# A change to a kernel

A Trainium2 kernel in raw Bass. Each change is traced through the code before it is run; then its result is given, and at the end why.

## The inputs

The reference program's inputs, by name, type and shape:

~~~text
L0_attn_x: float32 [8, 256, 128]
L0_attn_Wqkv: float32 [128, 384]
L0_attn_bqkv: float32 [384]
L0_attn_Wout: float32 [128, 128]
L0_attn_bout: float32 [128]
L0_ffn_gate_w: float32 [128, 16]
L0_ffn_gate_b: float32 [16]
L0_ffn_shared_wg: float32 [128, 64]
L0_ffn_shared_wu: float32 [128, 64]
L0_ffn_shared_wd: float32 [64, 128]
L0_ffn_experts_wg: float32 [16, 128, 64]
L0_ffn_experts_wu: float32 [16, 128, 64]
L0_ffn_experts_wd: float32 [16, 64, 128]
~~~

## The kernel

This version passes the check below. Parts that the changes do not touch are left out, as marked.

~~~python
import numpy as np
import concourse.bass as bass
from concourse import mybir
from contextlib import ExitStack
B, T, C, H, D = 8, 256, 128, 16, 8
E, I, TOPK = 16, 64, 2
P = 128
GB = 2
G = B // GB
GT = GB * T
NTB = GT // P
NT = G * NTB
SB = T // P
NQ = 4
QB = H // NQ
NBLK = B * QB
LEAD = 4
NX = E + 1
PRODUCTS = ((0, 0), (1, 0), (2, 0), (0, 1), (1, 1), (0, 2))
RUNS = (((0, 3, 0), (3, 2, 0), (5, 1, 0)), ((0, 3, 0), (3, 2, 1), (5, 1, 2)))
WRITES = sum(len(runs) for runs in RUNS)
TERMS = len(PRODUCTS)
PARTS = 3
KROWS = TERMS * D
MROW = 2 * KROWS
MROWS = 2 * PARTS
KALL = MROW + MROWS
SCALE = float(D) ** -0.5
EPS = 1e-5
QT = 4
QUADS = 12
TILES = QT * QUADS
SLOTS = TILES * P
RING = 3
ZERO = 387
OUTS = 3
FIRST, LAST = -LEAD, NBLK + 1
FIRST_SHARED, FIRST_SPARSE = 0, 46
XRING = 7
XW = C + 1
PICKED = 8
SCRATCH_ORDER = ((0, 2), (1, 0), (0, 1), (1, 1), (0, 0), (1, 2))
SPLIT_STAGES = 5
PART_STAGES = (1, 3, 4)
SPLIT_BLOCK = {
    (1, 0, 0): -3, (1, 1, 0): -2, (1, 0, 1): 2, (1, 1, 1): 2,
    (2, 0, 0): 5, (2, 1, 0): 5, (2, 0, 1): 10, (2, 1, 1): 10,
    (3, 0, 0): 14, (3, 1, 0): 15, (3, 0, 1): 17, (3, 1, 1): 18,
}
RESIDUAL_BLOCK = {11: 0, 12: 1, 13: 2, 16: 3}
SCRATCH_BLOCK = {2: -1, 3: 4, 4: 7, 5: 12, 6: 16, 7: 19}
ROUTE_STAGES = 12
PLACE_STAGES = 7
ROUTE_STEP = -14
PLACE_STEP = -5
SORTED_LEAD, STORED_LAG = 5, 12
SCATTER_BLOCK = -1
SCATTERS = 4
GATHER_BLOCK = 20
GATHERS = 4
BETWEEN = 4
GATHER_TILES = tuple(range(NT - NTB, NT)) + tuple(range(NT - NTB))
def gather_order():
    order = []
    for n in range(NT + BETWEEN):
        if n < NT:
            order.append((n, 0))
        if n >= BETWEEN:
            order.append((n - BETWEEN, 1))
    return order
def sparse_step(j):
    return FIRST_SPARSE + (5 * j) // 2
def plan():
    at = {}
    def put(kind, n, blk, i):
        at.setdefault((blk, i), []).append((kind, n))
    put("RANK", 0, (PLACE_STEP - 2) // 4, (PLACE_STEP - 2) % 4)
    for g in range(G):
        step = 4 * FIRST_SHARED + 4 * g
        put("U", g, step // 4, step % 4)
        put("H", g, (step + 3) // 4, (step + 3) % 4)
    for h in range(2 * B):
        put("M", h, (8 * h - 6) // 4, (8 * h - 6) % 4)
    for g, blk in ((1, 0), (2, 8), (3, 16)):
        put("V", g, blk, 3)
    for g, blk in ((1, -4), (2, 2), (3, 12)):
        put("Q0", g, blk, 0)
        put("Q1", g, blk, 2)
        put("K0", g, blk + 1, 0)
        put("K1", g, blk + 1, 2)
    for j in range(QUADS):
        step = sparse_step(j)
        for kind, late in (("T", 0), ("U", 2), ("H", 7), ("D", 10)):
            put(kind, G + j, (step + late) // 4, (step + late) % 4)
    for b in range(B):
        blk = QB * (b + 1)
        put("T1", b, blk + 1, 0)
        if b < B - 1:
            put("T2", b, blk + 1, 2)
        if (b < B - 2 and b % GB == 1) or b == B - 2:
            put("O1", b, blk + 2, 1)
    return at
PROLOGUE = (("X", 0), ("Q0", 0), ("Q1", 0), ("K0", 0), ("K1", 0), ("X", 1), ("X", 2), ("X", 3), ("GATE", 0),
            ("V", 0))
EPILOGUE = (("T2", B - 1), ("O1", B - 1))
PLAN = plan()
def items(blk, i):
    return PLAN.get((blk, i), [])
def items_before(blk, i):
    return PLAN.get((blk - 1, NQ - 1) if i == 0 else (blk, i - 1), [])
def steps():
    return [(blk, i) for blk in range(FIRST, LAST + 1) for i in range(NQ)]
def ring_uses():
    listed = list(PROLOGUE) + [what for at in steps() for what in items(*at)] + list(EPILOGUE)
    return {what: k for k, what in enumerate(listed)}
def last_projection(b):
    return b - 1 if b % GB == 0 else b - 2
def projected_tiles(b):
    first = 0 if b < B - 2 else SB * (b % GB)
    return first, SB * (b % GB + 1)
def layer_kernel(nc, x, wqk, wv, bias, wout, bout, gate_w, gate_b, wgu, wd,
                 cos, sin, ident, identb, iota, steps128, earlier, before, tileno, kones, out):
    f32, bf16, u32, i32 = mybir.dt.float32, mybir.dt.bfloat16, mybir.dt.uint32, mybir.dt.int32
    ALU = mybir.AluOpType
    ACT = mybir.ActivationFunctionType
    AX = mybir.AxisListType
    F_USE = ring_uses()
    q_dram = nc.dram_tensor("q_parts", [B, 4, NQ, KROWS, T], bf16).ap()
    k_dram = nc.dram_tensor("k_parts", [B, 4, NQ, KROWS, T], bf16).ap()
    xs_dram = nc.dram_tensor("x_sorted", [SLOTS, XW], f32).ap()
    ys_dram = nc.dram_tensor("y_sorted", [SLOTS, C], f32).ap()
    ctx = ExitStack()
    with ctx:
        def sb(name, shape, dt=f32):
            return ctx.enter_context(nc.sbuf_tensor(name, shape, dt))
        def ps(name):
            return ctx.enter_context(nc.psum_tensor(name, [P, 512], f32))
        def sem(name):
            return ctx.enter_context(nc.semaphore(name))
# ... lines 140 to 143 left out
        ones_sb = sb("ones_sb", [P, P], bf16)
# ... lines 145 to 148 left out
        bias_sb = sb("bias_sb", [P, 5])
        bout_sb = sb("bout_sb", [P, C])
        gateb_sb = sb("gateb_sb", [1, NT, E])
        one_row = sb("one_row", [1, P])
# ... lines 153 to 160 left out
        veps, std, rstd = sb("veps", [P, G, NTB]), sb("std", [P, G, NTB]), sb("rstd", [P, G, NTB])
        shift = sb("shift", [P, G, NTB])
        xw = sb("xw", [P, G, NTB, XW])
        resid = sb("resid", [P, G, NTB, C])
        xT = sb("xT", [P, G, GT])
        rope = sb("rope", [P, 2, 2, GT])
        rest = sb("rest", [P, 2, GT])
        parts = sb("parts", [P, 2, PARTS, GT], bf16)
        q_hat = sb("q_hat", [P, 2, H // 2, T], bf16)
# ... lines 170 to 186 left out
        mask = sb("mask", [P, NT + 1, E], bf16)
# ... lines 188 to 195 left out
        slot_of = sb("slot_of", [P, NT, TOPK], u32)
        xs = sb("xs", [P, XRING, QT, XW])
# ... lines 198 to 205 left out
        PV, F = ps("PV"), [ps("Fa"), ps("Fb"), ps("Fc")]
# ... lines 207 to 209 left out
        consts_ready, ys_zeroed, hat_zeroed, vx_const, wd_zeroed = (sem(s) for s in (
            "consts_ready", "ys_zeroed", "hat_zeroed", "vx_const", "wd_zeroed"))
        xs_zeroed = sem("xs_zeroed")
        stats_ready, std_ready, shift_ready, xn_ready = (sem(s) for s in (
            "stats_ready", "std_ready", "shift_ready", "xn_ready"))
        bout_added, shared_halved = sem("bout_added"), sem("shared_halved")
        rope_added, rest_ready = sem("rope_added"), sem("rest_ready")
        parts_done = [sem("parts_done0"), sem("parts_done1")]
        scratch_done = [sem("scratch_done0"), sem("scratch_done1")]
        hat_ld = [sem(f"hat_ld{i}") for i in range(4)]
# ... lines 220 to 226 left out
        xs_ld = [sem(f"xs_ld{j}") for j in range(XRING)]
        th_ready, th_scaled, hid_weighed = sem("th_ready"), sem("th_scaled"), sem("hid_weighed")
        ys_done = [sem(f"ys_done{k}") for k in range(OUTS)]
        first_added = [sem(f"first_added{k}") for k in range(PICKED)]
        both_added = [sem(f"both_added{g}") for g in range(G)]
        out_done = sem("out_done")
        dve_step, pool_step = sem("dve_step"), sem("pool_step")
        block = ctx.enter_context(nc.Block())
        def bank_of(key):
            return F[F_USE[key] % RING]
        def filled(engine, key):
            engine.wait_ge(f_ready[F_USE[key] % RING], F_USE[key] // RING + 1)
        def emptied(engine, key):
            engine.wait_ge(f_read[F_USE[key] % RING], F_USE[key] // RING + 1)
        def scratch_run(b, w, run):
            g, slot = b // GB, b % GB
            cols = slice(slot * T, (slot + 1) * T)
            dram, (first, count, part) = (q_dram, k_dram)[w], RUNS[w][run]
            src = parts[:, w, part:part + count, cols] if w == 0 else \
                parts[:, w, part:part + 1, cols].broadcast_to([P, count, T])
            return dram[b].rearrange("a j k t -> (a j) k t").rearrange(
                "a (d x) t -> (a d) x t", x=TERMS)[:, first:first + count, :], src
        def hat_rows(h, w, r):
            b, half = h // 2, h % 2
            slot = b % 2
            rows, pairs = slice(KROWS * r, KROWS * (r + 1)), slice(NQ * half, NQ * (half + 1))
            hat = q_hat[rows, slot, pairs, :] if w == 0 else k_hat[rows, slot, pairs, r, :]
            return hat, (q_dram, k_dram)[w][b, 2 * half + r].rearrange("j k t -> k j t")
        def split_stage(engine, queue, stage, w, g, slot):
            cols = slice(slot * T, (slot + 1) * T)
            whole, left, part = rope[:, w, 0, cols], rest[:, w, cols], [parts[:, w, k, cols] for k in range(PARTS)]
            if stage == 0:
                return engine.tensor_tensor(whole, whole, rope[:, w, 1, cols], ALU.add)
            if stage == 1:
                if g:
                    queue.wait_ge(scratch_done[slot], 16 * WRITES * g)
                return engine.tensor_scalar(part[0], whole, 1.0, 1.0, ALU.mult, ALU.mult)
            if stage == 2:
                return engine.tensor_tensor(left, whole, part[0], ALU.subtract)
            if stage == 3:
                return engine.tensor_scalar(part[1], left, 1.0, 1.0, ALU.mult, ALU.mult)
            return engine.tensor_tensor(part[2], left, part[1], ALU.subtract)
        @block.sync
        def _(sp):
# ... lines 271 to 286 left out
            def scratch(b):
                g, slot = b // GB, b % GB
                if b:
                    sp.wait_ge(parts_done[slot], 2 * PARTS * (g + 1))
                for at, (w, run) in enumerate(SCRATCH_ORDER):
                    if b or w == 0:
                        if not b:
                            sp.wait_ge(parts_done[0], at + 1)
                        dram, parted = scratch_run(b, w, run)
                        sp.dma_start(dram, parted).then_inc(scratch_done[slot], 16)
            def load_hats(h):
                sp.wait_ge(scratch_done[(h // 2) % 2], 16 * WRITES * (h // 4 + 1))
                if h < 4:
                    sp.wait_ge(hat_zeroed, 2)
                else:
                    sp.wait_ge(s2_ready, 2 * NQ * (h - 3))
                for r in range(2):
                    for w in range(1 if h < 2 else 2):
                        hat, dram = hat_rows(h, w, r)
                        sp.dma_start(hat, dram).then_inc(hat_ld[h % 4], 16)
            def load_max(h):
                emptied(sp, ("M", h))
                if h >= 4:
                    sp.wait_ge(s2_ready, 2 * NQ * (h - 3))
                half = h % 2
                sp.dma_start(q_hat[MROW:KALL, (h // 2) % 2, NQ * half:NQ * (half + 1), :],
                             mT[0:MROWS * NQ, h % 2, :]).then_inc(max_ld[h % 4], 16)
# ... lines 314 to 322 left out
            def store_sorted(j):
                rows = ys_dram.rearrange("(j i p) c -> j p i c", i=QT, p=P)
                emptied(sp, ("D", G + j))
                sp.dma_start(rows[j], ys[:, j % OUTS]).then_inc(ys_done[j % OUTS], 16)
# ... lines 327 to 344 left out
                        store_sorted(j)
                if (4 * blk + i + 5) % 8 == 0 and 0 <= 4 * blk + i + 5 < 16 * B:
                    load_max((4 * blk + i + 5) // 8)
            for g in range(G - 1):
                sp.wait_ge(both_added[g], 16 * NTB)
                sp.dma_start(out[g], resid[:, g]).then_inc(out_done, 16)
            last = resid[:, G - 1]
            for s in range(GB):
                emptied(sp, ("O1", GB * (G - 1) + s))
                sp.dma_start(out[G - 1][:, SB * s:SB * (s + 1), :], last[:, SB * s:SB * (s + 1), :]).then_inc(out_done, 16)
            sp.wait_ge(out_done, 16 * (G + 1))
        @block.tensor
        def _(pe):
            owners = {}
            def take(key):
                if F_USE[key] >= RING:
                    pe.wait_ge(f_read[F_USE[key] % RING], F_USE[key] // RING)
                return bank_of(key)
            def give(key, last):
                last.then_inc(f_ready[F_USE[key] % RING], 1)
# ... lines 365 to 513 left out
                                            start=(r == 0 and s == 0), stop=(r == 1 and s == SB - 1))
                if s == SB - 1:
                    last.then_inc(pv_done, 1)
            for kind, n in PROLOGUE:
                fill(kind, n)
            for blk, i in steps():
                q = blk + LEAD
# ... lines 521 to 531 left out
        def _(act):
# ... lines 533 to 540 left out
            def read(kind, n):
                key = (kind, n)
                bank, done = bank_of(key), f_read[F_USE[key] % RING]
                if kind == "X":
                    filled(act, key)
                    nc.scalar.activation(xT[:, n, :], bank[:], ACT.Copy).then_inc(done, 1)
                elif kind == "V":
                    filled(act, key)
                    if n == 0:
                        act.wait_ge(vx_const, 1)
                    elif n >= 2:
                        act.wait_ge(pv_done, QB * GB * (n - 1))
                    v = bank[:].rearrange("p (t a r d) -> p t a r d", t=NTB, r=2, d=D)
                    nc.scalar.activation(vx[:, n % 2, :, 0, :, 0:D], v[:, :, :, 0, :], ACT.Copy)
                    nc.scalar.activation(vx[:, n % 2, :, 1, :, 2 * D:3 * D], v[:, :, :, 1, :], ACT.Copy).then_inc(done, 1)
                elif kind == "RANK":
                    filled(act, key)
                    nc.scalar.activation(counts[:].rearrange("p t e -> p (t e)"), bank[:, 0:(NT + 1) * E],
                                         ACT.Copy).then_inc(done, 1)
                elif kind == "GATE":
                    filled(act, key)
                    nc.scalar.activation(sig[:].rearrange("p t e -> p (t e)"), bank[:, 0:NT * E], ACT.Exp,
                                         scale=-1.0).then_inc(done, 1)
                elif kind == "T":
                    filled(act, key)
                    if n >= G + 2:
                        filled(act, ("U", n - 2))
                    nc.scalar.activation(xsT[:, n % 2, :], bank[:], ACT.Copy).then_inc(done, 1)
                elif kind == "U":
                    filled(act, key)
                    if n >= 2:
                        emptied(act, ("U", n - 2))
                    gate = bank[:].rearrange("p (t u i) -> p t u i", u=2, i=I)[:, :, 0, :]
                    nc.scalar.activation(th[:, n % 2], gate, ACT.Tanh, scale=0.5).then_inc(th_ready, 1)
                elif kind == "H":
                    filled(act, key)
                    if n >= G + 2:
                        filled(act, ("D", n - 2))
                    into = shidT[:, n, :] if n < G else hidT[:, n % 2, :]
                    nc.scalar.activation(into, bank[:, 0:2 * P], ACT.Copy).then_inc(done, 1)
                elif kind == "D":
                    filled(act, key)
                    j = n - G
                    if j >= OUTS:
                        act.wait_ge(ys_done[j % OUTS], 16 * (j // OUTS))
                    nc.scalar.activation(ys[:, j % OUTS].rearrange("p t c -> p (t c)"), bank[:], ACT.Copy).then_inc(done, 1)
                elif kind == "M":
                    filled(act, key)
                    if n >= 2:
                        act.wait_ge(max_ld[(n - 2) % 4], 16 * ((n - 2) // 4 + 1))
                    nc.scalar.activation(mT[0:MROWS * NQ, n % 2, :], bank.bitcast(bf16)[0:MROWS * NQ, 0:T],
                                         ACT.Copy).then_inc(done, 1)
                elif kind == "T2":
                    filled(act, key)
                    if n >= GB:
                        filled(act, ("O1", last_projection(n)))
                    nc.scalar.activation(attnT[:, (n % GB) * T:(n % GB + 1) * T], bank[:, 0:T], ACT.Identity,
                                         bias=bias_sb[:, 4:5]).then_inc(done, 1)
            def normalise(g):
                act.wait_ge(shift_ready, 1 if g == 0 else 2)
                for t in range(NTB):
                    nc.scalar.activation(xw[:, g, t, 0:C], x_sb[:, g, t, :], ACT.Identity, bias=shift[:, g, t:t + 1],
                                         scale=rstd[:, g, t:t + 1]).then_inc(xn_ready, 1)
            act.wait_ge(stats_ready, 1)
            nc.scalar.activation(std[:, 0], veps[:, 0], ACT.Sqrt).then_inc(std_ready, 1)
            normalise(0)
            read("X", 0)
            for w in range(2):
                act.wait_ge(rope_added, w + 1)
                nc.scalar.activation(parts[:, w, 0, 0:T], rope[:, w, 0, 0:T], ACT.Copy).then_inc(parts_done[0], 1)
            for w in range(2):
                act.wait_ge(rest_ready, w + 1)
                nc.scalar.activation(parts[:, w, 1, 0:T], rest[:, w, 0:T], ACT.Copy).then_inc(parts_done[0], 1)
            for at, (w, run) in enumerate(SCRATCH_ORDER):
                if w == 1:
                    act.wait_ge(parts_done[0], at + 1)
                    dram, parted = scratch_run(0, w, run)
                    act.dma_start(dram, parted).then_inc(scratch_done[0], 16)
            act.wait_ge(stats_ready, 2)
            nc.scalar.activation(std[:, 1:], veps[:, 1:], ACT.Sqrt).then_inc(std_ready, 1)
            for g in range(1, G):
                normalise(g)
            for g in range(1, G):
                read("X", g)
            act.wait_ge(scratch_done[0], 16 * WRITES)
            act.wait_ge(hat_zeroed, 2)
            for h in range(2):
                for r in range(2):
                    hat, dram = hat_rows(h, 1, r)
                    act.dma_start(hat, dram).then_inc(hat_ld[h], 16)
            read("GATE", 0)
            read("V", 0)
            act.dma_start(wgu_sb[:], wgu).then_inc(ld_up, 16)
            act.wait_ge(wd_zeroed, 1)
            for z in range(2):
# ... lines 636 to 638 left out
            def halve_shared():
                act.wait_ge(ld_down, 32)
                for z in range(2):
                    half = wd_sb[z][I * z:I * (z + 1), E * C:(E + 1) * C]
                    nc.scalar.activation(half, half, ACT.Copy, scale=0.5).then_inc(shared_halved, 1)
            def exponentials(head):
                act.wait_ge(s2_ready, head + 1)
                if head >= 2 * NQ and head % NQ == 0:
                    act.wait_ge(pv_done, head // NQ - 1)
                nc.scalar.activation(probs[:, head % (2 * NQ), :], S2[head % 2][:], ACT.Exp,
                                     scale=SCALE).then_inc(exp_done, 1)
            for blk, i in steps():
                if blk == 1 and i == 0:
                    halve_shared()
                if i == 2 and blk >= 1 and blk % QB == 0:
                    b = blk // QB - 1
                    act.wait_ge(pv_done, QB * (b + 1))
                    if b:
                        filled(act, ("T1", b - 1))
                    nc.scalar.activation(pv_sb[:].rearrange("p a t -> p (a t)"), PV[:], ACT.Copy).then_inc(pv_copied, 1)
                for kind, n in items_before(blk, i):
                    read(kind, n)
                if 0 <= blk < NBLK:
                    exponentials(blk * NQ + i)
            for kind, n in EPILOGUE:
                read(kind, n)
        @block.vector
        def _(dve):
            counted = [0]
            def step(instruction):
                counted[0] += 1
                instruction.then_inc(dve_step, 1)
            def settled():
                dve.wait_ge(dve_step, counted[0])
            def after(instruction):
                step(instruction)
                settled()
            def moments(gs):
                for g in gs:
                    dve.wait_ge(ld_x[g], 16)
                    for t in range(NTB):
                        last = nc.vector.bn_stats(stats[:, g, t, :], x_sb[:, g, t, :])
                step(last)
            def variances(gs):
                settled()
                for g in gs:
                    for t in range(NTB):
                        last = nc.vector.bn_aggr(mv[:, g, t, :], stats[:, g, t, :])
                after(last)
                nc.vector.tensor_scalar(veps[:, gs[0]:gs[-1] + 1], mv[:, gs[0]:gs[-1] + 1, :, 1], EPS, None,
                                        ALU.add).then_inc(stats_ready, 1)
            def inverse_std(gs, count):
                dve.wait_ge(std_ready, count)
                after(nc.vector.reciprocal(rstd[:, gs[0]:gs[-1] + 1], std[:, gs[0]:gs[-1] + 1]))
# ... lines 693 to 724 left out
            def place_rows(stage):
                key = ("RANK", 0)
                if stage == 0:
                    emptied(dve, key)
                    step(nc.vector.tensor_tensor(
                        over[:], steps_sb[:].unsqueeze(1).broadcast_to([P, E, E]),
                        counts[:, NT, :].unsqueeze(2).broadcast_to([P, E, E]), ALU.is_lt))
                elif stage == 1:
                    settled()
                    step(nc.vector.tensor_reduce(ntile[:], over[:], axis=AX.X, op=ALU.add))
                elif stage == 2:
                    settled()
                    step(nc.vector.tensor_tensor(over[:], before_sb[:], ntile[:].unsqueeze(1).broadcast_to([P, E, E]),
                                                 ALU.mult))
                elif stage == 3:
                    settled()
                    step(nc.vector.tensor_reduce(base[:], over[:], axis=AX.X, op=ALU.add))
                elif stage == 4:
                    settled()
                    nc.vector.tensor_tensor(place[:], counts[:, 0:NT, :], base[:].unsqueeze(1).broadcast_to([P, NT, E]),
                                            ALU.add)
                    step(nc.vector.scalar_tensor_tensor(ends[:], ntile[:], float(P), base[:], ALU.mult, ALU.add))
                elif stage == 5:
                    settled()
                    after(nc.vector.tensor_tensor(
                        placed[:], hot[:], place[:].unsqueeze(2).broadcast_to([P, NT, TOPK, E]), ALU.mult))
                    after(nc.vector.tensor_reduce(topf[:], placed[:], axis=AX.X, op=ALU.add))
                    nc.vector.tensor_copy(slot_of[:], topf[:]).then_inc(slot_ready, 1)
                elif stage == 6:
                    settled()
                    after(nc.vector.tensor_tensor(
                        passed[:], ends[0:1].unsqueeze(1).broadcast_to([1, TILES, E]),
                        tileno_sb[:].unsqueeze(2).broadcast_to([1, TILES, E]), ALU.is_le))
                    after(nc.vector.tensor_reduce(owner[:], passed[:], axis=AX.X, op=ALU.add))
                    nc.vector.tensor_scalar(owner_at[:], owner[:], float(E - 1), float(P), ALU.min,
                                            ALU.mult).then_inc(owner_ready, 1)
            def split_maxima(h, stage):
                slot, half = (h // 2) % 2, h % 2
                m = mx[:, slot, half].rearrange("p t r j -> p (t r) j")
                part = [md[:, :, :, k, :].rearrange("p t r j -> p (t r) j") for k in range(PARTS)]
                left = mrest[:].rearrange("p (a j) -> p a j", j=NQ)
                if stage == 0:
                    dve.wait_ge(s1_read, 2 * NQ * (h + 1))
                    if h:
                        filled(dve, ("M", h - 1))
                    step(nc.vector.tensor_copy(part[0], m))
                elif stage == 1:
                    settled()
                    step(nc.vector.tensor_tensor(left, m, part[0], ALU.subtract))
                elif stage == 2:
                    settled()
                    step(nc.vector.tensor_copy(part[1], left))
                else:
                    settled()
                    nc.vector.tensor_tensor(part[2], left, part[1], ALU.subtract).then_inc(md_ready, 1)
            def read(kind, n):
                key = (kind, n)
                bank, done = bank_of(key), f_read[F_USE[key] % RING]
                if kind in ("Q0", "Q1", "K0", "K1"):
                    w, half = "QK".index(kind[0]), int(kind[1])
                    if n == 0:
                        dve.wait_ge(ld_rope, 32)
                        dve.wait_ge(ld_bias, 16)
                    else:
                        dve.wait_ge(parts_done[1], PARTS * (2 * n - 1 + w))
                    filled(dve, key)
                    nc.vector.scalar_tensor_tensor(rope[:, w, half, :], bank[:], bias_sb[:, 2 * w + half:2 * w + half + 1],
                                                   (cos_sb, sin_sb)[half][:], ALU.add, ALU.mult).then_inc(done, 1)
                elif kind == "U":
                    both = bank[:].rearrange("p (t u i) -> p t u i", u=2, i=I)
                    dve.wait_ge(th_ready, n + 1)
                    nc.vector.scalar_tensor_tensor(th[:, n % 2], th[:, n % 2], 1.0, both[:, :, 0, :],
                                                   ALU.add, ALU.mult).then_inc(th_scaled, 1)
                    if n >= 2:
                        filled(dve, ("H", n - 2))
                    dve.wait_ge(th_scaled, n + 1)
                    nc.vector.tensor_tensor(hid[:, n % 2].rearrange("p (t i) -> p t i", i=I), th[:, n % 2],
                                            both[:, :, 1, :], ALU.mult).then_inc(done, 1)
                elif kind == "T1":
                    filled(dve, key)
                    both = bank[:].rearrange("p (u a k) -> p u a k", u=2 * SB, k=2 * D)
                    after(nc.vector.reciprocal(rden[:], both[:, :, :, D]))
                    if n:
                        filled(dve, ("T2", n - 1))
                    nc.vector.tensor_tensor(attn[:].rearrange("p t (u a d) -> p (t u) a d", u=2, d=D),
                                            both[:, :, :, 0:D],
                                            rden[:].unsqueeze(3).broadcast_to([P, 2 * SB, 2 * NQ, D]),
                                            ALU.mult).then_inc(done, 1)
                elif kind == "O1":
                    first, end = projected_tiles(n)
                    g = n // GB
                    into = resid[:, g, first:end, :].rearrange("p t c -> p (t c)")
                    dve.wait_ge(bout_added, g + 1)
                    if g == G - 1:
                        dve.wait_ge(both_added[g], 16 * NTB)
                    filled(dve, key)
                    nc.vector.tensor_tensor(into, into, bank[:, first * P:end * P], ALU.add).then_inc(done, 1)
            nc.vector.memset(k_hat[0:MROW, 0].rearrange("p a r t -> p (a r t)").bitcast(u32), 0).then_inc(hat_zeroed, 1)
            moments([0])
            variances([0])
            moments([1])
            def shifts(gs, count):
                inverse_std(gs, count)
                g = slice(gs[0], gs[-1] + 1)
                nc.vector.scalar_tensor_tensor(shift[:, g], mv[:, g, :, 0], -1.0, rstd[:, g], ALU.mult,
                                               ALU.mult).then_inc(shift_ready, 1)
            shifts([0], 1)
            for w, kind in enumerate("QK"):
                read(kind + "0", 0)
                read(kind + "1", 0)
                emptied(dve, (kind + "0", 0))
                emptied(dve, (kind + "1", 0))
                split_stage(nc.vector, dve, 0, w, 0, 0).then_inc(rope_added, 1)
                if w == 0:
                    moments([2])
            for w in range(2):
                dve.wait_ge(parts_done[0], w + 1)
                split_stage(nc.vector, dve, 2, w, 0, 0).then_inc(rest_ready, 1)
            moments([3])
            for w in range(2):
                dve.wait_ge(parts_done[0], 4)
                split_stage(nc.vector, dve, 4, w, 0, 0).then_inc(parts_done[0], 1)
            variances([1, 2, 3])
            shifts([1, 2, 3], 2)
            for blk, i in steps():
                q, at = blk + LEAD, 4 * blk + i
                h, stage = (at + 8) // 8, 2 * ((at + 8) % 8)
                splitting = 0 <= h < 2 * B and stage < 4
                if splitting:
                    split_maxima(h, stage)
                for kind, n in items_before(blk, i):
                    read(kind, n)
                if 0 <= q < NBLK:
                    if i == 0 and q % 2 == 0 and q >= 8:
                        dve.wait_ge(md_ready, q // 2 - 3)
                    dve.wait_ge(s1_ready, q * NQ + i + 1)
                    nc.vector.tensor_reduce(mx[:, (q // QB) % 2, (q // 2) % 2, :, q % 2, i],
                                            S1[i % 2][:].rearrange("p (t s) -> p t s", t=SB),
                                            axis=AX.X, op=ALU.max, negate=True).then_inc(s1_read, 1)
                if splitting:
                    split_maxima(h, stage + 1)
# ... lines 866 to 870 left out
                        place_rows(stage)
            for kind, n in EPILOGUE:
                read(kind, n)
        @block.gpsimd
        def _(pool):
            counted = [0]
            def after(instruction):
                counted[0] += 1
                instruction.then_inc(pool_step, 1)
                pool.wait_ge(pool_step, counted[0])
            nc.gpsimd.memset(ys[:, 0].rearrange("p t c -> p (t c)"), 0.0).then_inc(ys_zeroed, 1)
            nc.gpsimd.memset(k_hat[0:MROW, 1].rearrange("p a r t -> p (a r t)").bitcast(u32), 0).then_inc(hat_zeroed, 1)
            nc.gpsimd.memset(one_row[:], 1.0)
            nc.gpsimd.memset(ones_sb[:], 1.0)
            nc.gpsimd.memset(mask[:, NT, :], 0.0).then_inc(consts_ready, 1)
            after(nc.gpsimd.memset(vx[:].rearrange("p g t r a k -> p (g t r a k)"), 0.0))
            for r in range(2):
                last = nc.gpsimd.memset(vx[:, :, :, r, :, 2 * D * r + D:2 * D * r + 2 * D].rearrange(
                    "p g t a k -> p (g t) a k"), 1.0)
            last.then_inc(vx_const, 1)
            pool.wait_ge(vx_const, 1)
            after(nc.gpsimd.memset(wd_sb[0][I:P, :], 0.0))
            nc.gpsimd.memset(wd_sb[1][0:I, :], 0.0).then_inc(wd_zeroed, 1)
            pool.wait_ge(wd_zeroed, 1)
            def split_batch(w, g, slot):
                for kind in ("Q0", "Q1") if w == 0 else ("K0", "K1"):
                    emptied(pool, (kind, g))
                for stage in range(SPLIT_STAGES):
                    instruction = split_stage(nc.gpsimd, pool, stage, w, g, slot)
                    if stage not in PART_STAGES:
                        after(instruction)
                        continue
                    instruction.then_inc(parts_done[slot], 1)
                    if stage < SPLIT_STAGES - 1:
                        pool.wait_ge(parts_done[slot], PARTS * (2 * g + w) + PART_STAGES.index(stage) + 1)
            def residual(g):
                pool.wait_ge(xn_ready, NTB * (g + 1))
                after(nc.gpsimd.tensor_tensor(resid[:, g], x_sb[:, g], xw[:, g, :, 0:C], ALU.add))
                if g == 0:
                    pool.wait_ge(ld_wout, 32)
                nc.gpsimd.tensor_tensor(resid[:, g], resid[:, g], bout_sb[:].unsqueeze(1).broadcast_to([P, NTB, C]),
                                        ALU.add).then_inc(bout_added, 1)
            def weights_beside(k, part):
                rows = slice(part * NT // 2, (part + 1) * NT // 2)
                if k:
                    pool.wait_ge(scattered[part], 16 * NT // 2)
                else:
                    pool.wait_ge(wk_ready, 1)
                nc.gpsimd.tensor_scalar(xw[:].rearrange("p g t c -> p (g t) c")[:, rows, C], wk[:, rows, k], 1.0, 1.0,
                                        ALU.mult, ALU.mult).then_inc(weights_set, 1)
            def scatter(n):
                k, t = n // NT, n % NT
                part = 2 * t // NT
                if n == 0:
                    pool.wait_ge(xs_zeroed, 16)
                    pool.wait_ge(slot_ready, 1)
                if t % (NT // 2) == 0:
                    weights_beside(k, part)
                    pool.wait_ge(weights_set, 2 * k + part + 1)
                nc.gpsimd.indirect_dma_start(
                    xs_dram, bass.IndirectOffsetOnAxis(ap=slot_of[:, t, k:k + 1], axis=0),
                    xw[:, t // NTB, t % NTB, :], None).then_inc(scattered[part], 16)
            def weigh(j):
                emptied(pool, ("U", G + j))
                rows = hid[:, (G + j) % 2].rearrange("p (t i) -> p t i", i=I)
                nc.gpsimd.tensor_tensor(rows, rows, xs[:, j % XRING, :, C:XW].broadcast_to([P, QT, I]),
                                        ALU.mult).then_inc(hid_weighed, 1)
            def gather(p, k):
                t = GATHER_TILES[p]
                g, at = t // NTB, t % NTB
                if p == 0 and k == 0:
                    for j in range(OUTS):
                        pool.wait_ge(ys_done[j], 16 * (QUADS // OUTS))
                if k == 0:
                    if g < G - 1:
                        emptied(pool, ("O1", GB * g + 1))
                    pool.wait_ge(bout_added, g + 1)
                else:
                    pool.wait_ge(first_added[p % PICKED], 16 * (p // PICKED + 1))
                nc.gpsimd.indirect_dma_start(
                    resid[:, g, at, :], None, ys_dram, bass.IndirectOffsetOnAxis(ap=slot_of[:, t, k:k + 1], axis=0),
                    compute_op=ALU.add).then_inc(both_added[g] if k else first_added[p % PICKED], 16)
            for w in range(2):
                split_batch(w, 0, 1)
            for blk, i in steps():
                if i == 0:
# ... lines 957 to 961 left out
                    first = SCATTERS * (blk - SCATTER_BLOCK)
                    for n in range(max(first, 0), min(first + SCATTERS, TOPK * NT)):
                        scatter(n)
                    first = GATHERS * (blk - GATHER_BLOCK)
                    for p, k in gather_order()[max(first, 0):max(first + GATHERS, 0)]:
                        gather(p, k)
                for j in range(QUADS):
                    if sparse_step(j) + 3 == 4 * blk + i:
                        weigh(j)
    return nc
def score_order():
    half, parity, j, d = np.unravel_index(np.arange(C), (2, 2, NQ, D))
    return (8 * half + 2 * j + parity) * D + d
def rope_tables():
    d = score_order() % D
    freq = (np.float32(1.0) / np.float32(10000.0) ** (np.arange(0, D, 2, dtype=np.float32) / np.float32(D))).astype(np.float32)
    angle = (np.arange(T, dtype=np.float32)[None, :] * freq[d % (D // 2)][:, None]).astype(np.float32)
    sign = np.where(d < D // 2, -1.0, 1.0).astype(np.float32)[:, None]
    return (np.tile(np.cos(angle).astype(np.float32), (1, GB)),
            np.tile((np.sin(angle) * sign).astype(np.float32), (1, GB)))
def kernel(**inputs):
# ... lines 983 to 998 left out
    order = np.arange(P)
    arrays = {
# ... lines 1001 to 1010 left out
        "iota": np.tile(np.arange(E, dtype=np.float32), (P, 1)),
        "steps128": np.tile(P * np.arange(E, dtype=np.float32), (P, 1)),
        "earlier": (order[:, None] < order[None, :]).astype(np.float32).astype(bf),
        "before": np.tile(P * (np.arange(E)[None, :] < np.arange(E)[:, None]).astype(np.float32), (P, 1, 1)),
# ... lines 1015 to 1019 left out
    for name, array in arrays.items():
        array = np.ascontiguousarray(array)
        feeds[f"in_{name}"] = array
        args.append(nc.dram_tensor(f"in_{name}", array.shape, mybir.dt.from_np(array.dtype), kind="ExternalInput").ap())
    args.append(nc.dram_tensor("out", [G, P, NTB, C], mybir.dt.float32, kind="ExternalOutput").ap())
# ... lines 1025 to 1028 left out
~~~

## The check

Each version is built for the chip and then run in the instruction-level simulator with its race detector on. The run must end, and the outputs must be finite and agree with the reference within bounds. A version can fail by a data race, a semaphore race, a deadlock, NaN or inf, wrong values, a read of memory that it has not written, or a refusal by the build. The simulator fills memory that was never written with NaN and refuses most reads of bytes that still belong to an earlier tile.

## Change 1, to the kernel above

~~~diff
--- before.py
+++ after.py
@@ -35,39 +35,31 @@
 ZERO = 387
 OUTS = 3
 FIRST, LAST = -LEAD, NBLK + 1
-FIRST_SHARED, FIRST_SPARSE = 0, 46
+FIRST_SHARED, FIRST_SPARSE = 0, 48
+WARM = 40
 XRING = 7
 XW = C + 1
-PICKED = 8
+PICKED = 3
 SCRATCH_ORDER = ((0, 2), (1, 0), (0, 1), (1, 1), (0, 0), (1, 2))
 SPLIT_STAGES = 5
 PART_STAGES = (1, 3, 4)
 SPLIT_BLOCK = {
-    (1, 0, 0): -3, (1, 1, 0): -2, (1, 0, 1): 2, (1, 1, 1): 2,
-    (2, 0, 0): 5, (2, 1, 0): 5, (2, 0, 1): 10, (2, 1, 1): 10,
-    (3, 0, 0): 14, (3, 1, 0): 15, (3, 0, 1): 17, (3, 1, 1): 18,
+    (1, 0, 0): -4, (1, 1, 0): -4, (1, 0, 1): -3, (1, 1, 1): -3,
+    (2, 0, 0): 6, (2, 1, 0): 6, (2, 0, 1): 10, (2, 1, 1): 10,
+    (3, 0, 0): 13, (3, 1, 0): 14, (3, 0, 1): 16, (3, 1, 1): 17,
 }
-RESIDUAL_BLOCK = {11: 0, 12: 1, 13: 2, 16: 3}
-SCRATCH_BLOCK = {2: -1, 3: 4, 4: 7, 5: 12, 6: 16, 7: 19}
+RESIDUAL_BLOCK = {11: 0, 12: 1, 13: 2, 15: 3}
+SCRATCH_BLOCK = {2: -1, 3: 1, 4: 8, 5: 12, 6: 16, 7: 19}
 ROUTE_STAGES = 12
 PLACE_STAGES = 7
-ROUTE_STEP = -14
-PLACE_STEP = -5
-SORTED_LEAD, STORED_LAG = 5, 12
-SCATTER_BLOCK = -1
+ROUTE_STEP = -16
+PLACE_STEP = -8
+SORTED_LEAD, STORED_LAG = 4, 12
+SCATTER_BLOCK = -2
 SCATTERS = 4
-GATHER_BLOCK = 20
-GATHERS = 4
-BETWEEN = 4
-GATHER_TILES = tuple(range(NT - NTB, NT)) + tuple(range(NT - NTB))
-def gather_order():
-    order = []
-    for n in range(NT + BETWEEN):
-        if n < NT:
-            order.append((n, 0))
-        if n >= BETWEEN:
-            order.append((n - BETWEEN, 1))
-    return order
+GATHER_BLOCK = 21
+ADD_STEPS = (113, 117, 125)
+GATHER_GROUPS = (G - 1,) + tuple(range(G - 1))
 def sparse_step(j):
     return FIRST_SPARSE + (5 * j) // 2
 def plan():
@@ -81,9 +73,9 @@
         put("H", g, (step + 3) // 4, (step + 3) % 4)
     for h in range(2 * B):
         put("M", h, (8 * h - 6) // 4, (8 * h - 6) % 4)
-    for g, blk in ((1, 0), (2, 8), (3, 16)):
+    for g, blk in ((0, -3), (1, 0), (2, 8), (3, 16)):
         put("V", g, blk, 3)
-    for g, blk in ((1, -4), (2, 2), (3, 12)):
+    for g, blk in ((2, 2), (3, 12)):
         put("Q0", g, blk, 0)
         put("Q1", g, blk, 2)
         put("K0", g, blk + 1, 0)
@@ -101,7 +93,7 @@
             put("O1", b, blk + 2, 1)
     return at
 PROLOGUE = (("X", 0), ("Q0", 0), ("Q1", 0), ("K0", 0), ("K1", 0), ("X", 1), ("X", 2), ("X", 3), ("GATE", 0),
-            ("V", 0))
+            ("Q0", 1), ("Q1", 1), ("K0", 1), ("K1", 1))
 EPILOGUE = (("T2", B - 1), ("O1", B - 1))
 PLAN = plan()
 def items(blk, i):
@@ -163,7 +155,7 @@
         xw = sb("xw", [P, G, NTB, XW])
         resid = sb("resid", [P, G, NTB, C])
         xT = sb("xT", [P, G, GT])
-        rope = sb("rope", [P, 2, 2, GT])
+        rope = sb("rope", [P, 2, 2, 2, GT])
         rest = sb("rest", [P, 2, GT])
         parts = sb("parts", [P, 2, PARTS, GT], bf16)
         q_hat = sb("q_hat", [P, 2, H // 2, T], bf16)
@@ -227,8 +219,7 @@
         xs_ld = [sem(f"xs_ld{j}") for j in range(XRING)]
         th_ready, th_scaled, hid_weighed = sem("th_ready"), sem("th_scaled"), sem("hid_weighed")
         ys_done = [sem(f"ys_done{k}") for k in range(OUTS)]
-        first_added = [sem(f"first_added{k}") for k in range(PICKED)]
-        both_added = [sem(f"both_added{g}") for g in range(G)]
+        gathered, picked_added = [sem(f"gathered{k}") for k in range(PICKED)], sem("picked_added")
         out_done = sem("out_done")
         dve_step, pool_step = sem("dve_step"), sem("pool_step")
         block = ctx.enter_context(nc.Block())
@@ -254,9 +245,9 @@
             return hat, (q_dram, k_dram)[w][b, 2 * half + r].rearrange("j k t -> k j t")
         def split_stage(engine, queue, stage, w, g, slot):
             cols = slice(slot * T, (slot + 1) * T)
-            whole, left, part = rope[:, w, 0, cols], rest[:, w, cols], [parts[:, w, k, cols] for k in range(PARTS)]
+            whole, left, part = rope[:, g % 2, w, 0, cols], rest[:, w, cols], [parts[:, w, k, cols] for k in range(PARTS)]
             if stage == 0:
-                return engine.tensor_tensor(whole, whole, rope[:, w, 1, cols], ALU.add)
+                return engine.tensor_tensor(whole, whole, rope[:, g % 2, w, 1, cols], ALU.add)
             if stage == 1:
                 if g:
                     queue.wait_ge(scratch_done[slot], 16 * WRITES * g)
@@ -289,11 +280,10 @@
                 if b:
                     sp.wait_ge(parts_done[slot], 2 * PARTS * (g + 1))
                 for at, (w, run) in enumerate(SCRATCH_ORDER):
-                    if b or w == 0:
-                        if not b:
-                            sp.wait_ge(parts_done[0], at + 1)
-                        dram, parted = scratch_run(b, w, run)
-                        sp.dma_start(dram, parted).then_inc(scratch_done[slot], 16)
+                    if not b:
+                        sp.wait_ge(parts_done[0], at + 1)
+                    dram, parted = scratch_run(b, w, run)
+                    sp.dma_start(dram, parted).then_inc(scratch_done[slot], 16)
             def load_hats(h):
                 sp.wait_ge(scratch_done[(h // 2) % 2], 16 * WRITES * (h // 4 + 1))
                 if h < 4:
@@ -301,7 +291,7 @@
                 else:
                     sp.wait_ge(s2_ready, 2 * NQ * (h - 3))
                 for r in range(2):
-                    for w in range(1 if h < 2 else 2):
+                    for w in range(2):
                         hat, dram = hat_rows(h, w, r)
                         sp.dma_start(hat, dram).then_inc(hat_ld[h % 4], 16)
             def load_max(h):
@@ -345,9 +335,10 @@
                         store_sorted(j)
                 if (4 * blk + i + 5) % 8 == 0 and 0 <= 4 * blk + i + 5 < 16 * B:
                     load_max((4 * blk + i + 5) // 8)
-            for g in range(G - 1):
-                sp.wait_ge(both_added[g], 16 * NTB)
-                sp.dma_start(out[g], resid[:, g]).then_inc(out_done, 16)
+            for at, g in enumerate(GATHER_GROUPS):
+                if g < G - 1:
+                    sp.wait_ge(picked_added, TOPK * (at + 1))
+                    sp.dma_start(out[g], resid[:, g]).then_inc(out_done, 16)
             last = resid[:, G - 1]
             for s in range(GB):
                 emptied(sp, ("O1", GB * (G - 1) + s))
@@ -514,6 +505,9 @@
                                             start=(r == 0 and s == 0), stop=(r == 1 and s == SB - 1))
                 if s == SB - 1:
                     last.then_inc(pv_done, 1)
+            pe.wait_ge(consts_ready, 1)
+            for n in range(WARM):
+                nc.tensor.matmul(PV[:, 0:P], ones_sb[:], ones_sb[:], start=True, stop=True)
             for kind, n in PROLOGUE:
                 fill(kind, n)
             for blk, i in steps():
@@ -605,31 +599,19 @@
             nc.scalar.activation(std[:, 0], veps[:, 0], ACT.Sqrt).then_inc(std_ready, 1)
             normalise(0)
             read("X", 0)
+            act.wait_ge(stats_ready, 2)
+            nc.scalar.activation(std[:, 1:], veps[:, 1:], ACT.Sqrt).then_inc(std_ready, 1)
             for w in range(2):
+                normalise(w + 1)
                 act.wait_ge(rope_added, w + 1)
-                nc.scalar.activation(parts[:, w, 0, 0:T], rope[:, w, 0, 0:T], ACT.Copy).then_inc(parts_done[0], 1)
+                nc.scalar.activation(parts[:, w, 0, 0:T], rope[:, 0, w, 0, 0:T], ACT.Copy).then_inc(parts_done[0], 1)
             for w in range(2):
                 act.wait_ge(rest_ready, w + 1)
                 nc.scalar.activation(parts[:, w, 1, 0:T], rest[:, w, 0:T], ACT.Copy).then_inc(parts_done[0], 1)
-            for at, (w, run) in enumerate(SCRATCH_ORDER):
-                if w == 1:
-                    act.wait_ge(parts_done[0], at + 1)
-                    dram, parted = scratch_run(0, w, run)
-                    act.dma_start(dram, parted).then_inc(scratch_done[0], 16)
-            act.wait_ge(stats_ready, 2)
-            nc.scalar.activation(std[:, 1:], veps[:, 1:], ACT.Sqrt).then_inc(std_ready, 1)
-            for g in range(1, G):
-                normalise(g)
+            normalise(3)
             for g in range(1, G):
                 read("X", g)
-            act.wait_ge(scratch_done[0], 16 * WRITES)
-            act.wait_ge(hat_zeroed, 2)
-            for h in range(2):
-                for r in range(2):
-                    hat, dram = hat_rows(h, 1, r)
-                    act.dma_start(hat, dram).then_inc(hat_ld[h], 16)
             read("GATE", 0)
-            read("V", 0)
             act.dma_start(wgu_sb[:], wgu).then_inc(ld_up, 16)
             act.wait_ge(wd_zeroed, 1)
             for z in range(2):
@@ -785,10 +767,11 @@
                     if n == 0:
                         dve.wait_ge(ld_rope, 32)
                         dve.wait_ge(ld_bias, 16)
-                    else:
-                        dve.wait_ge(parts_done[1], PARTS * (2 * n - 1 + w))
+                    elif n >= 2:
+                        for slot in range(GB):
+                            dve.wait_ge(parts_done[slot], 2 * PARTS * (n - 1))
                     filled(dve, key)
-                    nc.vector.scalar_tensor_tensor(rope[:, w, half, :], bank[:], bias_sb[:, 2 * w + half:2 * w + half + 1],
+                    nc.vector.scalar_tensor_tensor(rope[:, n % 2, w, half, :], bank[:], bias_sb[:, 2 * w + half:2 * w + half + 1],
                                                    (cos_sb, sin_sb)[half][:], ALU.add, ALU.mult).then_inc(done, 1)
                 elif kind == "U":
                     both = bank[:].rearrange("p (t u i) -> p t u i", u=2, i=I)
@@ -816,7 +799,7 @@
                     into = resid[:, g, first:end, :].rearrange("p t c -> p (t c)")
                     dve.wait_ge(bout_added, g + 1)
                     if g == G - 1:
-                        dve.wait_ge(both_added[g], 16 * NTB)
+                        dve.wait_ge(picked_added, TOPK)
                     filled(dve, key)
                     nc.vector.tensor_tensor(into, into, bank[:, first * P:end * P], ALU.add).then_inc(done, 1)
             nc.vector.memset(k_hat[0:MROW, 0].rearrange("p a r t -> p (a r t)").bitcast(u32), 0).then_inc(hat_zeroed, 1)
@@ -829,23 +812,34 @@
                 nc.vector.scalar_tensor_tensor(shift[:, g], mv[:, g, :, 0], -1.0, rstd[:, g], ALU.mult,
                                                ALU.mult).then_inc(shift_ready, 1)
             shifts([0], 1)
+            moments([2])
+            moments([3])
+            variances([1, 2, 3])
+            shifts([1, 2, 3], 2)
             for w, kind in enumerate("QK"):
                 read(kind + "0", 0)
                 read(kind + "1", 0)
                 emptied(dve, (kind + "0", 0))
                 emptied(dve, (kind + "1", 0))
                 split_stage(nc.vector, dve, 0, w, 0, 0).then_inc(rope_added, 1)
-                if w == 0:
-                    moments([2])
             for w in range(2):
                 dve.wait_ge(parts_done[0], w + 1)
                 split_stage(nc.vector, dve, 2, w, 0, 0).then_inc(rest_ready, 1)
-            moments([3])
             for w in range(2):
                 dve.wait_ge(parts_done[0], 4)
                 split_stage(nc.vector, dve, 4, w, 0, 0).then_inc(parts_done[0], 1)
-            variances([1, 2, 3])
-            shifts([1, 2, 3], 2)
+            for kind in ("Q0", "Q1", "K0", "K1"):
+                read(kind, 1)
+            def add_picked(at):
+                g, slot = GATHER_GROUPS[at], at % PICKED
+                dve.wait_ge(bout_added, G)
+                dve.wait_ge(gathered[slot], 16 * TOPK * NTB * (at // PICKED + 1))
+                if g < G - 1:
+                    emptied(dve, ("O1", GB * g + 1))
+                for k in range(TOPK):
+                    if k:
+                        dve.wait_ge(picked_added, TOPK * at + k)
+                    nc.vector.tensor_tensor(resid[:, g], resid[:, g], xs[:, TOPK * slot + k, :, 0:C], ALU.add).then_inc(picked_added, 1)
             for blk, i in steps():
                 q, at = blk + LEAD, 4 * blk + i
                 h, stage = (at + 8) // 8, 2 * ((at + 8) % 8)
@@ -854,6 +848,8 @@
                     split_maxima(h, stage)
                 for kind, n in items_before(blk, i):
                     read(kind, n)
+                if at in ADD_STEPS:
+                    add_picked(ADD_STEPS.index(at))
                 if 0 <= q < NBLK:
                     if i == 0 and q % 2 == 0 and q >= 8:
                         dve.wait_ge(md_ready, q // 2 - 3)
@@ -871,6 +867,7 @@
                         place_rows(stage)
             for kind, n in EPILOGUE:
                 read(kind, n)
+            add_picked(G - 1)
         @block.gpsimd
         def _(pool):
             counted = [0]
@@ -878,11 +875,11 @@
                 counted[0] += 1
                 instruction.then_inc(pool_step, 1)
                 pool.wait_ge(pool_step, counted[0])
+            nc.gpsimd.memset(one_row[:], 1.0)
+            nc.gpsimd.memset(mask[:, NT, :], 0.0)
+            nc.gpsimd.memset(ones_sb[:], 1.0).then_inc(consts_ready, 1)
             nc.gpsimd.memset(ys[:, 0].rearrange("p t c -> p (t c)"), 0.0).then_inc(ys_zeroed, 1)
             nc.gpsimd.memset(k_hat[0:MROW, 1].rearrange("p a r t -> p (a r t)").bitcast(u32), 0).then_inc(hat_zeroed, 1)
-            nc.gpsimd.memset(one_row[:], 1.0)
-            nc.gpsimd.memset(ones_sb[:], 1.0)
-            nc.gpsimd.memset(mask[:, NT, :], 0.0).then_inc(consts_ready, 1)
             after(nc.gpsimd.memset(vx[:].rearrange("p g t r a k -> p (g t r a k)"), 0.0))
             for r in range(2):
                 last = nc.gpsimd.memset(vx[:, :, :, r, :, 2 * D * r + D:2 * D * r + 2 * D].rearrange(
@@ -935,21 +932,17 @@
                 rows = hid[:, (G + j) % 2].rearrange("p (t i) -> p t i", i=I)
                 nc.gpsimd.tensor_tensor(rows, rows, xs[:, j % XRING, :, C:XW].broadcast_to([P, QT, I]),
                                         ALU.mult).then_inc(hid_weighed, 1)
-            def gather(p, k):
-                t = GATHER_TILES[p]
-                g, at = t // NTB, t % NTB
-                if p == 0 and k == 0:
+            def gather(at):
+                g, slot = GATHER_GROUPS[at], at % PICKED
+                if at == 0:
                     for j in range(OUTS):
                         pool.wait_ge(ys_done[j], 16 * (QUADS // OUTS))
-                if k == 0:
-                    if g < G - 1:
-                        emptied(pool, ("O1", GB * g + 1))
-                    pool.wait_ge(bout_added, g + 1)
-                else:
-                    pool.wait_ge(first_added[p % PICKED], 16 * (p // PICKED + 1))
-                nc.gpsimd.indirect_dma_start(
-                    resid[:, g, at, :], None, ys_dram, bass.IndirectOffsetOnAxis(ap=slot_of[:, t, k:k + 1], axis=0),
-                    compute_op=ALU.add).then_inc(both_added[g] if k else first_added[p % PICKED], 16)
+                elif at >= PICKED:
+                    pool.wait_ge(picked_added, TOPK * (at - PICKED + 1))
+                for t in range(NTB):
+                    for k in range(TOPK):
+                        nc.gpsimd.indirect_dma_start(xs[:, TOPK * slot + k, t, 0:C], None, ys_dram, bass.IndirectOffsetOnAxis(
+                            ap=slot_of[:, NTB * g + t, k:k + 1], axis=0)).then_inc(gathered[slot], 16)
             for w in range(2):
                 split_batch(w, 0, 1)
             for blk, i in steps():
@@ -962,9 +955,8 @@
                     first = SCATTERS * (blk - SCATTER_BLOCK)
                     for n in range(max(first, 0), min(first + SCATTERS, TOPK * NT)):
                         scatter(n)
-                    first = GATHERS * (blk - GATHER_BLOCK)
-                    for p, k in gather_order()[max(first, 0):max(first + GATHERS, 0)]:
-                        gather(p, k)
+                    if 0 <= blk - GATHER_BLOCK < G:
+                        gather(blk - GATHER_BLOCK)
                 for j in range(QUADS):
                     if sparse_step(j) + 3 == 4 * blk + i:
                         weigh(j)
~~~

### Trace

1. Hunks in order.
- Constants: `FIRST_SPARSE` 48, `WARM` 40, `PICKED` 3, new split, residual, scratch, route, place and scatter blocks, `GATHER_BLOCK` 21, `ADD_STEPS`, `GATHER_GROUPS` = (3,0,1,2).
- `plan`/`PROLOGUE`: ("V",0) moves to step (-3,3); Q/K of group 1 move to the prologue. The F ring indices shift.
- `rope` gains an axis `g % 2`.
- Semaphores: `gathered[0..2]` and `picked_added` replace `first_added` and `both_added`.
- `split_stage`: `rope[:, g % 2, ...]`.
- SP: `scratch(0)` and `load_hats(0,1)` issue all their DMAs; `out` stores wait on `picked_added`.
- PE: 40 warm matmuls into `PV[:, 0:P]`.
- ACT prologue reordered, its scratch and hat DMAs removed.
- DVE: new `parts_done` waits, statistics earlier, group 1 read in the prologue, `add_picked`.
- Pool: memsets reordered; `gather` copies into `xs` slots 0..5.

2. Can the prologue deadlock? Ring indices: X0=0, Q0=1, Q1=2, K0=3, K1=4, X1=5, X2=6, X3=7, GATE=8, group 1 at 9..12. ACT waits `stats_ready` 2 after X0; DVE gives it in `variances([1,2,3])` without needing ACT beyond `std_ready` 1. `normalise(1)` waits `shift_ready` 2, given after `std_ready` 2. `rope_added` 1 and 2 need PE items 1..4, whose banks are freed by ACT's X0 read and DVE's reads. X1 needs `normalise(1)`, already issued. Item 9 takes Fa after X2 is read, item 11 takes Fc after GATE is read; ACT does both without DVE's group 1 reads. No cycle in the printed lines.

3. Does `parts_done[0]` still mean the same in `scratch(0)`? ACT gives counts 1..4 in the order (w0,p0), (w1,p0), (w0,p1), (w1,p1). `SCRATCH_ORDER` at=0 reads q part 0, at=1 k part 0, at=2 q parts 0-1, at=3 k part 1, at=4 q parts 0-2 (count 5), at=5 k part 2 (count 6, DVE). Six DMAs give 96 = `16 * WRITES`. The removed ACT waits, `scratch_done[0]` 96 and `hat_zeroed` 2, both stand in `load_hats`; `hat_ld` still gets 64 per h.

4. `rope` reuse. Group 1 writes half 1, untouched before. Group 2 writes half 0 after `parts_done[slot] >= 6` on both slots: group 0's last stage, which follows every read of `whole` through stage 2. Group 3 waits for 12, all of group 1; Pool finishes that in block -3. Slot 0 counts in `split_batch`: (1,0,0) waits 7, 8; (1,1,0) waits 10, 11. Growth is 8 KiB per partition; the total cannot be formed.

5. Does `rest` slot 0 pass safely to Pool? DVE's stage 4 of group 0 reads it; Pool's stage 1 waits `scratch_done[0]` 96, behind `parts_done[0]` 6. That wait orders the stage 2 write.

6. Pool against SP timing. Split (1,*,1) at block -3 needs `scratch_done[1]` 96 (batch 1, prologue part left out). Scratch 2 at -1 and 3 at 1 follow. (2,*,0) at 6 needs 192, scratch 4 at 8; (2,*,1) at 10, scratch 5 at 12; (3,*,0) at 13-14, scratch 6 at 16; (3,*,1) at 16-17, scratch 7 at 19. Each producer precedes its consumer.

7. Routing times. RANK is filled at step -10 and read by ACT at -9; `place_rows(0)` at -8 or later waits `emptied`. Route runs from -16 over 12 stages, which at one per step would pass -10; the passing code has the same shape (-14, 12 stages, RANK at -7). Seven steps were available there, six now. The pacing lines are left out and not guessed. Scatter starts at block -2 behind `slot_ready`; 32 scatters end in block 5.

8. Ring order in the loop. V0 at step -9 follows RANK (-10) and precedes M0 (-6); ACT reads all three in that order through `items_before`. Sparse steps are 48 + 5j//2: 48, 50, 53, ..., 75; D11 is filled at 85, stored at lag 12, step 87 (block 21, i=3). `gather(0)` at block 21, i=0, waits `ys_done[j]` 64, so Pool blocks until step 87 elsewhere. Pool's last `weigh(11)` is at step 78, its splits end at 17 and its residuals at 15, so nothing needed for D11 sits behind the wait.

9. Is `xs` free when gathered into? Before `gather(0)`, its readers are PE's T items and `weigh`. `ys_done` 64 follows every store, each behind `emptied(("D", G+j))`, ACT's read of D, PE's D matmul, which follows T on PE and H, which needs `hid_weighed`. All twelve quads' loads and reads are thereby ordered before `gather(0)`; gathers 1 and 2 come later on the Pool queue, after the same waits. Slots are `2*slot+k` ≤ 5 < 7, and `t` < NTB = 4 = QT. Within one gather, each DMA writes a distinct [128, 128] region, with a contiguous last dimension.

10. `gathered` counts. Each group gives 8 DMAs × 16 = 128. `add_picked` 0..2 wait 128 on slots 0..2, at=3 waits 256 on slot 0. The Trainium skill ("DMA: Bandwidth & Descriptors") warns that DMAs in flight on one semaphore can fill each other's count; here each wait is for the full total, and `gather(3)` starts only after `picked_added` ≥ 2, which follows DVE's wait for 128 and both reads of slots 0-1.

11. `add_picked` on `resid`. at=0 (g=3, step 113): waits `bout_added` 4; O1 6 is filled at block 30 (step 121) and waits `picked_added` 2. at=1 (g=0, step 117): O1 1 at block 10. at=2 (g=1, step 125): O1 3 at block 18. at=3 (g=2): O1 5 at block 26, read long before. Second adds wait for 1, 3, 5, 7. `picked_added` has one in-order producer. Pool blocks in `gather(3)` at block 24 until step 113, with no work left behind it.

12. Output stores. SP waits 4, 6, 8 for g = 0, 1, 2, the final 8 after DVE's epilogue. Group 3's stores wait `emptied` O1 6 and 7, behind `picked_added` 2. Five DMAs give 80 = `16 * (G + 1)`.

13. Warm matmuls. `ones_sb` is written by the memset that carries `consts_ready`. [128,128] bf16 operands give 128 fp32 columns in one bank. No other engine touches PV until `pv_done`, and later PE writes land in order, as the Trainium skill ("PSUM — Partial Sum Buffer") states for matmuls. They leave bits set on columns 0..127, which `start=(r == 0 and s == 0)` clears; the rest of `attend` is left out.

14. Pool memsets. `one_row` and `mask[:, NT]` precede the incrementing memset and overlap no neighbour; `one_row` rode on a later memset's increment before as well. A strict reading leaves `mask[:, NT]` resting on queue order alone, a possible report but not a certain one.

15. Weighing. No fault follows from the printed lines. Residual risks, in order: retimed route, place and `SORTED_LEAD` code in unseen lines (deadlock or race), PSUM bits in `attend`, SBUF space. The riskiest new access is the gather into `xs`, closed by `pool.wait_ge(ys_done[j], 16 * (QUADS // OUTS))` and `pool.wait_ge(picked_added, TOPK * (at - PICKED + 1))`. The version is expected to pass.

Verdict before the run: it passes the check (chance of passing: 62 in 100).

### Result

The version deadlocked.

~~~text
DeadlockException: Deadlock detected!
simulate(): machine quiescent with 7 timeline(s) still parked — deadlock:
  Core 0: PE waits for ACT, ACT waits for PE.
  Core 0: PE is stuck at I-1588 (TensorLoad, kernel.py:402): f_read0 (Sem152) is 23 and must be >= 24. ACT I-2854 (Activation, kernel.py:580) would add 1, but comes 3 instructions after I-2850, where ACT is stuck; 16 more instructions would add to it.
  Core 0: ACT is stuck at I-2850 (EventSemaphore, just before kernel.py:640): pv_done (Sem147) is 15 and must be >= 16. PE I-1601 (Matmult, kernel.py:502) would add 1, but comes 8 instructions after I-1588, where PE is stuck; 16 more instructions would add to it.
  Core 0: PL is stuck at I-4205 (TensorTensor, kernel.py:933): f_read2 (Sem154) is 23 and must be >= 24. ACT I-2874 (Activation, kernel.py:549) would add 1, but comes 16 instructions after I-2850, where ACT is stuck; 15 more instructions would add to it.
  Core 0: SP is stuck at I-243 (DMACopy, kernel.py:316): f_read0 (Sem152) is 23 and must be >= 24. ACT I-2854 (Activation, kernel.py:580) would add 1, but comes 3 instructions after I-2850, where ACT is stuck; 16 more instructions would add to it.
  Core 0: DVE is stuck at I-3653 (TensorScalarPtr, kernel.py:779): th_ready (Sem170) is 10 and must be >= 11. ACT I-2860 (Activation, kernel.py:568) would add 1, but comes 7 instructions after I-2850, where ACT is stuck; 5 more instructions would add to it.
~~~

## Trying a fix

ACT is stuck just before the PV copy: `act.wait_ge(pv_done, QB * (b + 1))` wants 16, so b = 3 at step 66. PE, which would give it, needs `f_read0` 24 for ring use 72. `FIRST_SPARSE` 48 sets this off. It puts D of quad 3, H of 4, U of 6 and T of 7 all in step 65 (offset 17), as uses 69 to 72. T reuses the bank of D. ACT reads D only through `items_before(16, 2)`, after the PV wait. With 46 the four met in step 63, clear of a copy. One repair is to free D before waiting for `pv_done`. Reading first keeps the new schedule. No other reader waits for `pv_done` ahead of an earlier step's items except V, whose count 16 is then already reachable.

~~~diff
--- before.py
+++ after.py
@@ -633,4 +633,6 @@
                 if blk == 1 and i == 0:
                     halve_shared()
+                for kind, n in items_before(blk, i):
+                    read(kind, n)
                 if i == 2 and blk >= 1 and blk % QB == 0:
                     b = blk // QB - 1
@@ -639,6 +641,4 @@
                         filled(act, ("T1", b - 1))
                     nc.scalar.activation(pv_sb[:].rearrange("p a t -> p (a t)"), PV[:], ACT.Copy).then_inc(pv_copied, 1)
-                for kind, n in items_before(blk, i):
-                    read(kind, n)
                 if 0 <= blk < NBLK:
                     exponentials(blk * NQ + i)
~~~

ACT now reads D at use 69 before it waits for `pv_done` 16, so PE can fill T at use 72 and go on to the matmul that gives the count. Among the steps before a PV copy only 65 has items, so nothing else moves, and no count or space changes. The remaining risk is a later fault hidden so far: five items in step 70, the gathers into `xs`, or a race in `add_picked`. These look ordered in the printed lines. Chance of passing: 84 in 100.

The patched version passed the check.

The run confirms the cause and the patch, which was not run on a chip: with D read first, PE reaches its sixteenth `pv_done` and no further fault shows. The patch cures the fault. It gives up a little freedom: the PV copy of step 66 now follows the four reads of step 65's items. The other PV copies have no items in the step before, so their order is as it was. The timing of the gathers was kept.

## Why change 1 failed

The rule comes from the code: `RING = 3`, so `take` makes the fourth fill of a step wait for the read of that step's first fill. With `FIRST_SPARSE` 46, step 65 held only ("H",9) and ("U",11), which protected the same ACT lines. A chip would hang too (not run): the waits are circular in program order, the first cause of hangs named in the Trainium skill ("Debugging Trainium Hangs").

The trace in hindsight. Step 8, "Ring order in the loop", listed "Sparse steps are 48 + 5j//2: 48, 50, 53, ..., 75" and went straight to D11 and `gather(0)`. It never added the lags 0, 2, 7, 10 per step, nor looked at what precedes ACT's reads.

That sum gives four sparse fills at steps 60, 65, 70 and 75 against three banks; with the other items, step 70 holds five and step 50 holds four. More fills than banks is not itself the fault, since the patched version keeps all of these. The printed ACT loop placed the `pv_done` wait before `read` at every sixteenth step from 18, among them 66, which follows 65. Where PE issues the sixteenth `pv_done` is left out, so the printed code showed a strong risk, not a certainty. Step 15's "No fault follows from the printed lines" passed over it, and its list of risks omits it.

The recounts of steps 3 to 7 and 10 to 13 hold. Step 14's doubt about `mask[:, NT]` concerns lines that the patched version keeps; the check raised nothing there.

To carry over. When a change shifts a schedule constant in a kernel that cycles PSUM banks through a ring, list the fills in order, across step boundaries too. For each fill, check whether the reading engine, before it frees the bank filled `RING` uses earlier, waits on PE work that comes after the new fill. Look first at the steps with more fills than banks.
